# A change to a kernel

A Trainium2 kernel in Tile. Each change is traced through the code before it is run; then its result is given, and at the end why.

## The kernel

This version passes the check below. Parts that the changes do not touch are left out, as marked.

~~~python
from contextlib import ExitStack
import concourse.bass as bass
import concourse.tile as tile
from concourse import mybir
from concourse.masks import make_identity
from concourse._compat import with_exitstack
F32 = mybir.dt.float32
BF16 = mybir.dt.bfloat16
F32R = mybir.dt.float32r
FP16 = mybir.dt.float16
I32 = mybir.dt.int32
U32 = mybir.dt.uint32
# ... lines 13 to 15 left out
PSUM = bass.MemoryType.PSUM
P = 128
EPS = 1e-5
SLOPE = 0.2
E1 = 1.718281828459045
TINY = 1.0e-30
# ... lines 22 to 44 left out
):
    nc = tc.nc
    B, N, F = x.shape
    H = W.shape[0]
    K = N // P
    C = F // P
    HALF = 512
    NH = N // HALF
    KH = HALF // P
    cpool = ctx.enter_context(tc.tile_pool(name="cpool", bufs=1))
    dpool = ctx.enter_context(tc.tile_pool(name="dpool", bufs=1, space=bass.MemoryType.DRAM))
    ident = cpool.tile([P, P], F32, name="ident")
    make_identity(nc, ident)
    mhalf = cpool.tile([P, 1], F32, name="mhalf")
    nc.vector.memset(mhalf, -0.5)
    vecs = cpool.tile([P, P], F32, name="vecs")
    s3 = cpool.tile([P, C], F32, name="s3")
    t3 = cpool.tile([P, C], F32, name="t3")
# ... lines 63 to 66 left out
    a_dram = [dpool.tile([H, N], F32, name=f"a_dram_{b}") for b in range(B)]
    adj16 = [dpool.tile([N, N], BF16, name=f"adj16_{b}") for b in range(B)]
    class Casts:
        def __init__(self):
            self.b = 0
            self.mark = cpool.tile([1, 1], F32, name="mark")
# ... lines 73 to 84 left out
    F1, F2 = F + 1, F + 2
    assert K == 8
    CAPS = (6, 4, 3, 3, 3, 3, 2, 2)
    CAT = [sum(CAPS[:q]) for q in range(K)]
# ... lines 89 to 95 stand in the diff
    nc.gpsimd.affine_select(
        tri16, ones16, pattern=[[1, P]], compare_op=ALU.is_gt, fill=0.0, base=0,
        channel_multiplier=-1,
    )
    far16 = cpool.tile([P, P], BF16, name="far16")
    nc.vector.tensor_scalar(far16, ident, 2048.0, None, ALU.mult)
    iota16 = cpool.tile([P, P, K], FP16, name="iota16")
    cols = cpool.tile([P, K], F32, name="cols")
    steps6 = cpool.tile([P, max(CAPS)], F32, name="steps6")
    row8 = cpool.tile([P, NC], F32, name="row8")
    caps = cpool.tile([P, K], F32, name="caps")
    most = cpool.tile([P, K], F32, name="most")
    nc.vector.memset(most, 0.0)
    with tc.tile_pool(name="ipool", bufs=1) as ipool:
# ... lines 110 to 115 left out
        tt = ipool.tile([P, max(CAPS)], I32, name="tt")
        nc.gpsimd.iota(tt, pattern=[[P, max(CAPS)]], base=2048, channel_multiplier=0)
        nc.vector.tensor_copy(steps6, tt)
        for q in range(K):
            nc.vector.memset(row8[:, CAT[q] : CAT[q] + CAPS[q]], float(K * N + q))
            nc.vector.memset(caps[:, q : q + 1], float(P * CAPS[q]))
        zero = ipool.tile([1, N], F32, name="zero")
# ... lines 123 to 128 stand in the diff
    def mask(pool, b, nm):
        mt = pool.tile([P, K, N], BF16, tag="mt", name=f"{nm}_{b}")
        tc.keep_in_program_order(nc.sync.dma_start_transpose(mt, adj16[b]))
        return mt
    def inv_std(out_ap, var_ap, tmp_ap):
        nc.vector.tensor_scalar(tmp_ap, var_ap, EPS, None, ALU.add)
        nc.gpsimd.tensor_tensor(out_ap, tmp_ap, mhalf.to_broadcast(list(tmp_ap.shape)), ALU.pow)
# ... lines 136 to 138 left out
    al_bc = cpool.tile([P, H], F32, name="al_bc")
    om_bc = cpool.tile([P, H], F32, name="om_bc")
    neg1 = cpool.tile([P, 1], F32, name="neg1")
    WW = cpool.tile([P, C, 2 * H], F32, name="WW")
    xw = cpool.tile([P, B, K, 2 * H], F32, name="xw")
# ... lines 144 to 147 left out
    def vectors1(wp, wps):
# ... lines 149 to 163 left out
        pc = wps.tile([P, 2 * H], F32, tag="aps", name="pc")
        for fc in range(C):
            nc.tensor.matmul(pc, ones, WW[:, fc, :], start=(fc == 0), stop=(fc == C - 1))
        mc = wp.tile([P, 2 * H], F32, name="mc")
# ... lines 168 to 179 left out
    with ExitStack() as l0:
        mpool = l0.enter_context(tc.tile_pool(name="mpool", bufs=2))
        spool = l0.enter_context(tc.tile_pool(name="spool", bufs=1))
        qpool = l0.enter_context(tc.tile_pool(name="qpool", bufs=1))
# ... lines 184 to 193 left out
        with tc.tile_pool(name="apool", bufs=1) as apool, tc.tile_pool(
            name="aps", bufs=2, space=PSUM
        ) as aps, tc.tile_pool(name="aps_w", bufs=4, space=PSUM) as aps_w:
# ... lines 197 to 201 left out
            rows = apool.tile([P, P], F32, name="rows")
# ... lines 203 to 242 left out
            KK = 2
# ... lines 244 to 246 left out
                    px = aps.tile([P, KK, C, P], F32, tag="px", name=f"px0_{b}_{kk}")
# ... lines 248 to 284 left out
        with tc.tile_pool(name="bpool", bufs=1) as bpool, tc.tile_pool(
            name="bps", bufs=2, space=PSUM
        ) as bps, tc.tile_pool(name="bps_t", bufs=2, space=PSUM) as bps_t:
# ... lines 288 to 460 left out
        with tc.tile_pool(name="wk", bufs=1) as wk, tc.tile_pool(
            name="ps_a", bufs=4, space=PSUM
        ) as ps_a, tc.tile_pool(name="ps_s", bufs=2, space=PSUM) as ps_s:
# ... lines 464 to 581 left out
    def dense(arm):
        mpool = arm.enter_context(tc.tile_pool(name="mpool", bufs=2))
        xpool = arm.enter_context(tc.tile_pool(name="xpool", bufs=2))
# ... lines 585 to 591 left out
        pk = arm.enter_context(tc.tile_pool(name="pk", bufs=1))
# ... lines 593 to 595 left out
        ps_f = arm.enter_context(tc.tile_pool(name="ps_f", bufs=1, space=PSUM))
        ps_s = arm.enter_context(tc.tile_pool(name="ps_s", bufs=2, space=PSUM))
# ... lines 598 to 606 left out
                self.mv = pk.tile([P, K, 2], F32, tag="mv", name=f"mv_{b}", bufs=2)
            def elu(self, oc):
                hv = self.h[:, oc, :]
                m = pk.tile([P, N], F32, tag="hm", name=f"hm_{self.b}_{oc}", bufs=1)
                nc.scalar.activation(
                    m, hv, AF.Exp, bias=t3[:, oc : oc + 1], scale=s3[:, oc : oc + 1]
                )
                nc.vector.tensor_scalar(
                    hv, hv, s3[:, oc : oc + 1], t31[:, oc : oc + 1], ALU.mult, ALU.add
                )
                nc.vector.scalar_tensor_tensor(hv, m, 1.0, hv, ALU.min, ALU.max)
# ... lines 618 to 638 left out
                self.rs = pk.tile([P, 3, K], F32, tag="rs", name=f"rs_{self.b}", bufs=2)
# ... lines 640 to 644 left out
            def scale(self, k):
                xk = self.x[:, k, :]
                nc.vector.tensor_scalar(
                    xk, xk, self.rs[:, 1, k : k + 1], self.rs[:, 2, k : k + 1], ALU.mult, ALU.add
                )
# ... lines 650 to 666 left out
            def split(self, k):
                if k == 0:
                    self.xs = pk.tile([P, K, 2, F2], F32R, tag="xs", name=f"xs_{self.b}", bufs=1)
                    nc.vector.memset(self.xs[:, :, 0, F:F2].bitcast(F32), 1.0)
                xk = self.x[:, k, :]
                nc.scalar.copy(self.xs[:, k, 0, 0:F], xk)
                nc.vector.tensor_tensor(
                    self.xs[:, k, 1, 0:F], xk, self.xs[:, k, 0, 0:F].bitcast(F32), ALU.subtract
                )
            def total(self):
                b = self.b
                t = pk.tile([P, 4, F], F32, tag="hm", name=f"t_{b}", bufs=1)
# ... lines 679 to 683 left out
                self.X = pk.tile([P, F], F32, tag="X", name=f"X_{b}", bufs=2)
                nc.scalar.copy(self.X, px)
                self.deg = pk.tile([P, K], F32, tag="deg", name=f"deg_{b}", bufs=2)
            def mask(self, it):
                self.mr[it] = pk.tile([P, K, P], F32R, tag="mr", name=f"mr_{self.b}_{it}", bufs=2)
                nc.gpsimd.dma_start(self.mr[it], self.mt[:, :, it * P : (it + 1) * P])
# ... lines 690 to 701 left out
                    self.S[it // 2] = pk.tile([P, 2, F], F32, tag="S", name=f"S_{b}_{it}", bufs=6)
# ... lines 703 to 724 left out
            def spread(self):
                e = pk.tile([P, H, K], F32, tag="e", name=f"e_{self.b}", bufs=2)
                nc.scalar.activation(
                    e, self.f[:, :, 0:H].rearrange("p k h -> p h k"), AF.Exp, scale=1.0 - SLOPE
                )
                pb = ps_s.tile([H * K, P], F32, tag="s", name=f"pA_{self.b}")
                nc.tensor.transpose(pb, e.rearrange("p h k -> p (h k)"), ident)
                ar = pk.tile([H * K, P], F32, tag="ar", name=f"ar_{self.b}", bufs=2)
                nc.scalar.copy(ar, pb)
                nc.sync.dma_start(a_dram[self.b].rearrange("h (k p) -> (h k) p", p=P), ar)
            def rows(self, h):
                self.A[h] = pk.tile([P, N], F32, tag="A", name=f"A_{self.b}_{h}", bufs=3)
                nc.sync.dma_start(self.A[h], a_dram[self.b][h].partition_broadcast(P))
# ... lines 738 to 742 left out
            def weights(self, h, hf, k):
                w = pk.tile([P, HALF], F32, tag="w", name=f"w_{self.b}_{h}_{hf}_{k}", bufs=2 * K)
                half = slice(hf * HALF, (hf + 1) * HALF)
                nc.vector.scalar_tensor_tensor(
                    w, self.A[h][:, half], self.ce[:, 0, k, h : h + 1], self.mt[:, k, half],
                    ALU.max, ALU.mult,
                )
                self.w[h, hf, k] = w
# ... lines 751 to 773 left out
            def turn(self):
                pt = ps_g.tile([P, C, P], F32, tag="t", name=f"pt_{self.nm}")
                for fc in range(C):
                    nc.tensor.transpose(pt[:, fc, :], self.s[:, fc * P : (fc + 1) * P], ident)
                self.sT = pk.tile([P, C, P], F32, tag="sT", name=f"sT_{self.nm}", bufs=3)
                nc.scalar.copy(self.sT, pt)
# ... lines 780 to 851 left out
        graphs = [Graph(b) for b in range(B)]
        first = side(graphs[0])
# ... lines 854 to 862 left out
        units = [(g, h, hf) for g in graphs for h in range(H) for hf in range(NH)]
        last, pv, ready = None, None, None
        for u, (g, h, hf) in enumerate(units):
# ... lines 866 to 894 left out
        last.mix()
        last.turn()
        last.linear(pv)
        epilogue(last.g, last.h, last.it // 2, pv)
# ... lines 899 to 911 stand in the diff
                self.S, self.mr, self.xc, self.mc, self.A, self.w = ({} for _ in range(6))
                self.pz, self.pm = {}, {}
            def load_mask(self):
                b = self.b
                if b in ready1:
                    self.mt = ready1[b]
# ... lines 918 to 925 stand in the diff
                nc.sync.dma_start(self.h, h_dram[b])
                self.mv = pk.tile([P, 2, K], F32, tag="mv", name=f"mv_{b}", bufs=2)
            def load_x(self):
# ... lines 929 to 945 stand in the diff
                    for kk in range(min(k, K)):
                        nc.tensor.matmul(
                            pp[:, k, :], ones16, self.act[:, kk, :],
                            start=(kk == 0), stop=(k == K and kk == K - 1),
                        )
                    if k < K:
# ... lines 952 to 971 stand in the diff
                nc.vector.tensor_tensor(
# ... lines 973 to 1015 stand in the diff
                self.A[it] = pk.tile([P, H, P], F32, tag="A", name=f"A_{self.b}_{it}", bufs=3)
# ... lines 1017 to 1078 stand in the diff
                    xk, xk, AF.Identity, bias=self.rs[:, 2, k : k + 1], scale=self.rs[:, 1, k : k + 1]
                )
# ... lines 1081 to 1095 stand in the diff
                nc.scalar.activation(
                    self.e, self.f[:, :, 0:H].rearrange("p k h -> p h k"), AF.Exp, scale=1.0 - SLOPE
                )
            def table(self):
# ... lines 1100 to 1129 stand in the diff
                for k in range(K):
                    lhsT = self.mr[it][:, k, :]
                    for part in (0, 1) if k < K - 1 else (1, 0):
                        n = F2 if part == 0 else F
                        nc.tensor.matmul(
                            pm[:, 0:n], lhsT, self.xs[:, k, part, 0:n],
                            start=(k == 0 and part == 0), stop=(k == K - 1 and part == 0),
# ... lines 1137 to 1169 stand in the diff
                self.g, self.it, self.hp = g, it, hp
                self.nm = f"{g.b}_{it}_{hp}"
            def addends(self):
                h = self.hp * HP
                self.v2 = pk.tile([P, HP, F], F32, tag="v", name=f"v_{self.nm}", bufs=4)
# ... lines 1175 to 1180 left out
            def gather(self, hh):
                if hh == 0:
                    self.pu = ps_u.tile([P, HP, 512], F32, tag="u", name=f"pu_{self.nm}")
                g, h = self.g, self.hp * HP + hh
                cs = range(CAT[self.it], CAT[self.it] + CAPS[self.it])
                for c in cs:
                    nc.tensor.matmul(
                        self.pu[:, hh, 0:F1], g.w[c][:, h, :], g.xc[c][:, 0:F1],
                        start=(c == cs[0]), stop=(c == cs[-1]),
# ... lines 1190 to 1207 stand in the diff
                for hh in range(HP):
                    for fc in range(C):
                        nc.tensor.transpose(
                            self.pt[:, hh, fc, :], self.s[:, hh, fc * P : (fc + 1) * P], ident
                        )
            def turned(self):
                self.sT = pk.tile([P, HP, C, P], F32, tag="sT", name=f"sT_{self.nm}", bufs=2)
                nc.scalar.copy(self.sT, self.pt)
            def linear(self):
                self.pv = ps_v.tile([P, HP, F], F32, tag="v", name=f"pv_{self.nm}")
                for hh in range(HP):
                    for fc in range(C):
                        nc.tensor.matmul(
                            self.pv[:, hh, :], self.sT[:, hh, fc, :],
                            W1s[:, fc, self.hp * HP + hh, :],
                            start=(fc == 0), stop=(fc == C - 1),
                        )
# ... lines 1225 to 1231 stand in the diff
                if self.hp == 0:
                    g.acc = pk.tile([P, HP, F], F32, tag="acc", name=f"acc_{nm}", bufs=2)
                    nc.vector.scalar_tensor_tensor(g.acc, self.m, 1.0, v, ALU.min, ALU.max)
                    return
# ... lines 1236 to 1240 left out
                st = pk.tile([P, 6], F32, tag="ost", name=f"ost_{nm}", bufs=2)
                self.mv = pk.tile([P, 2], F32, tag="omv", name=f"omv_{nm}", bufs=4)
                nc.vector.bn_stats(st, o)
                nc.vector.bn_aggr(self.mv, st)
                self.rs = pk.tile([P, 3], F32, tag="ors", name=f"ors_{nm}", bufs=4)
                nc.vector.tensor_scalar(self.rs[:, 0:1], self.mv[:, 1:2], EPS, None, ALU.add)
# ... lines 1247 to 1310 stand in the diff
        def do(n, *steps):
# ... lines 1312 to 1386 stand in the diff
    flag = cpool.tile([P, 1], I32, name="flag")
    nc.vector.tensor_reduce(over[:, 0:1], over, AX.X, ALU.max)
    nc.vector.tensor_copy(flag, over[:, 0:1])
# ... lines 1390 to 1400 left out
def kernel(**inputs):
# ... lines 1402 to 1407 left out
    arrays, args = {}, []
    for name in _INS:
        a = _np.ascontiguousarray(inputs[name])
        arrays[f"in_{name}_dram"] = a
        args.append(
            nc.dram_tensor(
# ... lines 1414 to 1416 left out
    for i, (shape, dtype) in enumerate(_OUTS):
        dt = _mybir.dt.from_np(_np.dtype(dtype))
        args.append(nc.dram_tensor(f"out_{i}_dram", shape, dt, kind="ExternalOutput").ap())
# ... lines 1420 to 1424 left out
~~~

## The check

Each version is built for the chip and then run in the instruction-level simulator with its race detector on. The run must end, and the outputs must be finite and agree with the reference within bounds. A version can fail by a data race, a semaphore race, a deadlock, NaN or inf, wrong values, a read of memory that it has not written, or a refusal by the build. The simulator fills memory that was never written with NaN and refuses most reads of bytes that still belong to an earlier tile. Tile gives a tile its slot at its first write; tiles of one tag take their slots in the order in which the code first writes them, while other ready work may be reordered; a deadlock over slots is found when the kernel is built. The race detector takes semaphore waits and drains, with what follows from them, as order. Queue order serves between TensorE's matmuls and transposes, except in the row-tile case below; on another engine it does not order a compute instruction's write after an earlier compute instruction's read, whatever the distance. It also counts as data races, when nothing orders them, two engines on one PSUM bank and 32-partition quadrant, reads included; two matmuls from different row tiles of one tiling mode into one bank and quadrant; and two Pool instructions in which different Q7 cores both read or both write the same 16 partitions, the cores being counted from each operand's start partition. A wait on an engine's compute instruction covers its earlier compute instructions. Most reads of SBUF or PSUM bytes last written under another tensor's name are refused, padding included.

## Change 1, to the kernel above

~~~diff
--- before.py
+++ after.py
@@ -89,7 +89,7 @@
     NC = sum(CAPS)
     XW = F1 + 2 * H
     xe_dram = [dpool.tile([N + 1, XW], F32, name=f"xe_dram_{i}") for i in range(2)]
-    mt_dram = [dpool.tile([N + 1, N], BF16, name=f"mt_dram_{i}") for i in range(2)]
+    mt_dram = [dpool.tile([N + 1, N], BF16, name=f"mt_dram_{i}") for i in range(3)]
     ones16 = cpool.tile([P, P], BF16, name="ones16")
     nc.vector.memset(ones16, 1.0)
     tri16 = cpool.tile([P, P], BF16, name="tri16")
@@ -123,6 +123,7 @@
         nc.vector.memset(zero, 0.0)
         for i in range(2):
             nc.gpsimd.dma_start(xe_dram[i][N : N + 1, :], zero[:, 0:XW])
+        for i in range(3):
             nc.gpsimd.dma_start(mt_dram[i][N : N + 1, :], zero)
     m1 = ExitStack()
     m1pool = m1.enter_context(tc.tile_pool(name="m1pool", bufs=1))
@@ -899,13 +900,22 @@
     t31 = cpool.tile([P, C], F32, name="t31")
     nc.vector.tensor_scalar(t31, t3, 1.0, None, ALU.add)
     with ExitStack() as l1:
-        xpool = l1.enter_context(tc.tile_pool(name="x1pool", bufs=2))
+        xpool = l1.enter_context(tc.tile_pool(name="x1pool", bufs=3))
         hpool = l1.enter_context(tc.tile_pool(name="hpool", bufs=1))
         pk = l1.enter_context(tc.tile_pool(name="pk", bufs=1))
         ps_u = l1.enter_context(tc.tile_pool(name="ps_u", bufs=2, space=PSUM))
         ps_t = l1.enter_context(tc.tile_pool(name="ps_t", bufs=1, space=PSUM))
         ps_v = l1.enter_context(tc.tile_pool(name="ps_v", bufs=1, space=PSUM))
         ps_s = l1.enter_context(tc.tile_pool(name="ps_s", bufs=2, space=PSUM))
+        TW = P + 2 * H
+        IW = pk.tile([P, C, TW], F32, name="IW")
+        for oc in range(C):
+            nc.vector.tensor_copy(IW[:, oc, 0:P], ident)
+        nc.vector.tensor_copy(IW[:, :, P:TW], WW)
+        ial_bc = pk.tile([P, H], F32, name="ial_bc")
+        nc.vector.tensor_scalar(ial_bc, al_bc, 0.0, TINY, ALU.is_equal, ALU.mult)
+        nc.vector.tensor_tensor(ial_bc, ial_bc, al_bc, ALU.add)
+        nc.vector.reciprocal(ial_bc, ial_bc)
         class Graph:
             def __init__(self, b):
                 self.b = b
@@ -918,8 +928,11 @@
                 else:
                     self.mt = m1pool.tile([P, K, N], BF16, tag="mt", name=f"mt1_{b}")
                     nc.sync.dma_start_transpose(self.mt, adj16[b])
-                self.rw = pk.tile([P, K, N], BF16, tag="rw", name=f"rw_{b}", bufs=1)
-                nc.sync.dma_start(self.rw, adj16[b].rearrange("(q p) j -> p q j", p=P))
+            def load_rows(self, hf):
+                self.rw = pk.tile([P, KH, N], BF16, tag="rw", name=f"rw_{self.b}_{hf}", bufs=1)
+                nc.sync.dma_start(
+                    self.rw, adj16[self.b].rearrange("(q p) j -> p q j", p=P)[:, hf * KH : (hf + 1) * KH]
+                )
             def load_h(self):
                 b = self.b
                 self.h = hpool.tile([P, C, N], F32, tag="h", name=f"h_{b}")
@@ -929,17 +942,20 @@
                 b = self.b
                 self.x = xpool.tile([P, K, XW], F32, tag="x", name=f"x1_{b}")
                 nc.sync.dma_start(self.x[:, :, 0:F], x[b].rearrange("(k p) f -> p k f", p=P))
-            def counts(self):
-                self.pc = ps_s.tile([P, K, K], F32, tag="s", name=f"pc_{self.b}")
+            def counts(self, hf):
+                self.pc = ps_s.tile([P, K, KH], F32, tag="s", name=f"pc_{self.b}_{hf}")
                 for k in range(K):
-                    for q in range(K):
+                    for q in range(KH):
                         nc.tensor.matmul(
                             self.pc[:, k, q : q + 1], self.rw[:, q, k * P : (k + 1) * P],
                             ones16[:, 0:1], start=True, stop=True,
                         )
-            def used(self):
-                self.act = pk.tile([P, K, K], BF16, tag="act", name=f"act_{self.b}", bufs=2)
-                nc.vector.tensor_scalar(self.act, self.pc, 1.0, None, ALU.min)
+            def used(self, hf):
+                if hf == 0:
+                    self.act = pk.tile([P, K, K], BF16, tag="act", name=f"act_{self.b}", bufs=2)
+                nc.vector.tensor_scalar(
+                    self.act[:, :, hf * KH : (hf + 1) * KH], self.pc, 1.0, None, ALU.min
+                )
             def places(self):
                 self.pp = pp = ps_s.tile([P, K + 1, K], F32, tag="s", name=f"pp_{self.b}")
                 for k in range(K + 1):
@@ -952,20 +968,19 @@
                         nc.tensor.matmul(pp[:, k, :], tri16, self.act[:, k, :], start=(k == 0), stop=False)
                         nc.tensor.matmul(pp[:, k, :], far16, self.act[:, k, :], start=False, stop=True)
             def placed(self):
-                b = self.b
-                pos = pk.tile([P, K + 1, K], F32, tag="pos", name=f"pos_{b}", bufs=1)
-                nc.scalar.copy(pos, self.pp)
-                nc.vector.tensor_tensor(most, most, pos[:, K, :], ALU.max)
+                b, pp = self.b, self.pp
+                nc.vector.tensor_tensor(most, most, pp[:, K, :], ALU.max)
                 pi = pk.tile([P, K, K], I32, tag="pi", name=f"pi_{b}", bufs=1)
-                nc.vector.tensor_copy(pi, pos[:, 0:K, :])
+                nc.vector.tensor_copy(pi, pp[:, 0:K, :])
                 nc.vector.tensor_scalar(pi, pi, P - 1, None, ALU.bitwise_and)
+                pos = pk.tile([P, K, K], F32, tag="pos", name=f"pos_{b}", bufs=1)
+                nc.vector.tensor_tensor(pos, pp[:, 0:K, :], pi, ALU.subtract)
                 self.r16 = pk.tile([P, K, K], FP16, tag="r16", name=f"r16_{b}", bufs=2)
                 nc.vector.tensor_copy(self.r16, pi.rearrange("p k q -> p q k"))
-                nc.vector.tensor_tensor(pos[:, 0:K, :], pos[:, 0:K, :], pi, ALU.subtract)
                 n = max(CAPS)
                 t = pk.tile([P, K * K, n], F32, tag="pt", name=f"ptt_{b}", bufs=1)
                 nc.vector.tensor_tensor(
-                    t, pos[:, 0:K, :].rearrange("p k q -> p (k q)").unsqueeze(2).to_broadcast([P, K * K, n]),
+                    t, pos.rearrange("p k q -> p (k q)").unsqueeze(2).to_broadcast([P, K * K, n]),
                     steps6.unsqueeze(1).to_broadcast([P, K * K, n]), ALU.is_equal,
                 )
                 self.t16 = pk.tile([P, K, K * n], FP16, tag="t16", name=f"t16_{b}", bufs=1)
@@ -973,43 +988,51 @@
                     self.t16, t.rearrange("p (k q) n -> p k (q n)", k=K),
                     cols.unsqueeze(2).to_broadcast([P, K, K * n]), ALU.mult,
                 )
-                self.oh = pk.tile([P, K, P, K], FP16, tag="rw", name=f"oh_{b}", bufs=1)
             def mark(self, q):
+                if q % KH == 0:
+                    self.oh = pk.tile([P, KH, P, K], FP16, tag="rw", name=f"oh_{self.b}_{q}", bufs=1)
                 nc.vector.tensor_tensor(
-                    self.oh[:, q], iota16, self.r16[:, q, :].unsqueeze(1).to_broadcast([P, P, K]),
+                    self.oh[:, q % KH], iota16, self.r16[:, q, :].unsqueeze(1).to_broadcast([P, P, K]),
                     ALU.is_equal,
                 )
-            def pick(self):
-                self.pl = ps_s.tile([P, NC], F32, tag="s", name=f"pl_{self.b}")
+            def pick(self, hf):
+                qs = range(hf * KH, (hf + 1) * KH)
+                c0 = CAT[qs[0]]
+                self.pl = ps_s.tile([P, NC], F32, tag="s", name=f"pl_{self.b}_{hf}")
                 n = max(CAPS)
-                for q in range(K):
+                for q in qs:
                     for k in range(K):
                         nc.tensor.matmul(
-                            self.pl[:, CAT[q] : CAT[q] + CAPS[q]],
-                            self.oh[:, q, :, k], self.t16[:, k, q * n : q * n + CAPS[q]],
+                            self.pl[:, CAT[q] - c0 : CAT[q] - c0 + CAPS[q]],
+                            self.oh[:, q % KH, :, k], self.t16[:, k, q * n : q * n + CAPS[q]],
                             start=(k == 0), stop=(k == K - 1),
                         )
             def store_mask(self):
                 nc.sync.dma_start(
-                    mt_dram[self.b % 2][0:N, :].rearrange("(k p) i -> p k i", p=P), self.mt
-                )
-            def indices(self):
+                    mt_dram[self.b % 3][0:N, :].rearrange("(k p) i -> p k i", p=P), self.mt
+                )
+            def indices(self, hf):
                 b = self.b
-                self.ix = pk.tile([P, NC], U32, tag="ix", name=f"ix_{b}", bufs=2)
-                self.im = pk.tile([P, NC], U32, tag="im", name=f"im_{b}", bufs=2)
-                nc.vector.tensor_scalar(self.ix, self.pl, float(N), None, ALU.add)
-                nc.vector.scalar_tensor_tensor(self.im, self.pl, float(K), row8, ALU.mult, ALU.add)
+                if hf == 0:
+                    self.ix = pk.tile([P, NC], U32, tag="ix", name=f"ix_{b}", bufs=2)
+                    self.im = pk.tile([P, NC], U32, tag="im", name=f"im_{b}", bufs=2)
+                cs = slice(0, CAT[KH]) if hf == 0 else slice(CAT[KH], NC)
+                pl = self.pl[:, 0 : cs.stop - cs.start]
+                nc.vector.tensor_scalar(self.ix[:, cs], pl, float(N), None, ALU.add)
+                nc.vector.scalar_tensor_tensor(
+                    self.im[:, cs], pl, float(K), row8[:, cs], ALU.mult, ALU.add
+                )
             def fetch_rows(self, c):
-                self.xc[c] = pk.tile([P, XW], F32, tag="xc", name=f"xc_{self.b}_{c}", bufs=17)
+                self.xc[c] = pk.tile([P, XW], F32, tag="xc", name=f"xc_{self.b}_{c}", bufs=15)
                 nc.gpsimd.indirect_dma_start(
                     out=self.xc[c], out_offset=None, in_=xe_dram[self.b % 2],
                     in_offset=bass.IndirectOffsetOnAxis(ap=self.ix[:, c : c + 1], axis=0),
                 )
             def fetch_mask(self, c):
-                self.mc[c] = pk.tile([P, P], BF16, tag="mc", name=f"mc_{self.b}_{c}", bufs=17)
+                self.mc[c] = pk.tile([P, P], BF16, tag="mc", name=f"mc_{self.b}_{c}", bufs=15)
                 nc.gpsimd.indirect_dma_start(
                     out=self.mc[c], out_offset=None,
-                    in_=mt_dram[self.b % 2].rearrange("n (q i) -> (n q) i", i=P),
+                    in_=mt_dram[self.b % 3].rearrange("n (q i) -> (n q) i", i=P),
                     in_offset=bass.IndirectOffsetOnAxis(ap=self.im[:, c : c + 1], axis=0),
                 )
             def rows(self, it):
@@ -1017,62 +1040,67 @@
                 nc.sync.dma_start(
                     self.A[it], a_dram[self.b][:, it * P : (it + 1) * P].partition_broadcast(P)
                 )
-            def weights(self, c):
+            def larger(self, c):
                 it = max(q for q in range(K) if CAT[q] <= c)
                 w = self.w[c] = pk.tile([P, H, P], F32, tag="w", name=f"w_{self.b}_{c}", bufs=12)
-                xc = self.xc[c]
                 for h in range(H):
-                    nc.vector.tensor_scalar(
-                        w[:, h, :], self.A[it][:, h, :], xc[:, F1 + h : F1 + h + 1],
-                        xc[:, F1 + H + h : F1 + H + h + 1], ALU.mult, ALU.max,
-                    )
-                nc.vector.tensor_tensor(
-                    w, w, self.mc[c].unsqueeze(1).to_broadcast([P, H, P]), ALU.mult
-                )
-            def elu(self, oc):
-                hv = self.h[:, oc, :]
-                m = pk.tile([P, N], F32, tag="hm", name=f"hm_{self.b}_{oc}", bufs=1)
+                    nc.scalar.mul(w[:, h, :], self.A[it][:, h, :], self.xc[c][:, F1 + h : F1 + h + 1])
+            def weights(self, c):
+                for h in range(H):
+                    nc.vector.scalar_tensor_tensor(
+                        self.w[c][:, h, :], self.w[c][:, h, :],
+                        self.xc[c][:, F1 + H + h : F1 + H + h + 1], self.mc[c], ALU.max, ALU.mult,
+                    )
+            def exps(self, oc, hf):
+                hv = self.h[:, oc, hf * HALF : (hf + 1) * HALF]
+                self.m = pk.tile([P, HALF], F32, tag="hm", name=f"hm_{self.b}_{oc}_{hf}", bufs=2)
                 nc.scalar.activation(
-                    m, hv, AF.Exp, bias=t3[:, oc : oc + 1], scale=s3[:, oc : oc + 1]
+                    self.m, hv, AF.Exp, bias=t3[:, oc : oc + 1], scale=s3[:, oc : oc + 1]
                 )
                 nc.scalar.activation(
                     hv, hv, AF.Identity, bias=t31[:, oc : oc + 1], scale=s3[:, oc : oc + 1]
                 )
-                nc.vector.scalar_tensor_tensor(hv, m, 1.0, hv, ALU.min, ALU.max)
+            def elu(self, oc, hf):
+                hv = self.h[:, oc, hf * HALF : (hf + 1) * HALF]
+                nc.vector.scalar_tensor_tensor(hv, self.m, 1.0, hv, ALU.min, ALU.max)
             def turn(self, k):
-                pz = self.pz[k] = ps_s.tile([P, F], F32, tag="s", name=f"pz_{self.b}_{k}")
+                pz = self.pz[k] = ps_s.tile([P, C, TW], F32, tag="s", name=f"pz_{self.b}_{k}")
                 for oc in range(C):
-                    nc.tensor.transpose(
-                        pz[:, oc * P : (oc + 1) * P], self.h[:, oc, k * P : (k + 1) * P], ident
+                    nc.tensor.matmul(
+                        pz[:, oc, :], self.h[:, oc, k * P : (k + 1) * P], IW[:, oc, :],
+                        start=True, stop=True,
                     )
             def residual(self, k):
+                if k == 0:
+                    self.fs = pk.tile([P, K, C, 2 * H], F32, tag="fs", name=f"fs_{self.b}", bufs=2)
+                    self.mv = pk.tile([P, 2, K], F32, tag="mv", name=f"mv_{self.b}", bufs=2)
                 xk = self.x[:, k, 0:F]
                 nc.vector.tensor_tensor_reduce(
-                    out=xk, in0=self.pz[k], in1=xk, scale=1.0, scalar=0.0,
+                    out=xk, in0=self.pz[k][:, :, 0:P], in1=xk.rearrange("p (c f) -> p c f", c=C),
+                    scale=1.0, scalar=0.0,
                     op0=ALU.add, op1=ALU.add, accum_out=self.mv[:, 0, k : k + 1],
                 )
-            def shares1(self):
-                self.pf = ps_s.tile([P, K, 2 * H], F32, tag="s", name=f"pf_{self.b}")
-                for k in range(K):
-                    for oc in range(C):
-                        nc.tensor.matmul(
-                            self.pf[:, k, :], self.h[:, oc, k * P : (k + 1) * P], WW[:, oc, :],
-                            start=(oc == 0), stop=(oc == C - 1),
-                        )
-            def means(self):
-                nc.vector.tensor_scalar(self.mv[:, 0], self.mv[:, 0], -1.0 / F, None, ALU.mult)
-                for k in range(K):
-                    d = pk.tile([P, F], BF16, tag="d", name=f"d_{self.b}_{k}", bufs=2)
+                nc.vector.tensor_copy(self.fs[:, k], self.pz[k][:, :, P:TW])
+            def means(self, hf):
+                mn = self.mv[:, 0, hf * KH : (hf + 1) * KH]
+                nc.vector.tensor_scalar(mn, mn, -1.0 / F, None, ALU.mult)
+            def squares(self, hf):
+                for k in range(hf * KH, (hf + 1) * KH):
+                    d = pk.tile([P, F], BF16, tag="d", name=f"d_{self.b}_{k}", bufs=1)
                     nc.scalar.activation(
                         d, self.x[:, k, 0:F], AF.Square, bias=self.mv[:, 0, k : k + 1], scale=1.0,
                         accum_out=self.mv[:, 1, k : k + 1],
                     )
+            def spans(self):
+                self.rs = pk.tile([P, 3, K], F32, tag="rs", name=f"rs_{self.b}", bufs=2)
+                nc.vector.tensor_scalar(
+                    self.rs[:, 0, :], self.mv[:, 1], 1.0 / F, EPS, ALU.mult, ALU.add
+                )
+                nc.gpsimd.tensor_tensor(
+                    self.rs[:, 1, :], self.rs[:, 0, :], mhalf.to_broadcast([P, K]), ALU.pow
+                )
             def norm(self):
-                self.rs = pk.tile([P, 3, K], F32, tag="rs", name=f"rs_{self.b}", bufs=2)
-                rs = self.rs
-                nc.vector.tensor_scalar(self.mv[:, 1], self.mv[:, 1], 1.0 / F, None, ALU.mult)
-                inv_std(rs[:, 1, :], self.mv[:, 1, :], rs[:, 0, :])
-                nc.vector.tensor_tensor(rs[:, 2, :], self.mv[:, 0], rs[:, 1, :], ALU.mult)
+                nc.vector.tensor_tensor(self.rs[:, 2, :], self.mv[:, 0], self.rs[:, 1, :], ALU.mult)
             def scale(self, k):
                 xk = self.x[:, k, 0:F]
                 nc.scalar.activation(
@@ -1081,15 +1109,17 @@
             def factors(self):
                 b = self.b
                 self.f = pk.tile([P, K, 2 * H], F32, tag="f", name=f"f_{b}", bufs=2)
-                nc.vector.tensor_tensor(self.f, self.pf, xw[:, b], ALU.add)
+                nc.vector.tensor_tensor(self.f, self.fs[:, :, 0], xw[:, b], ALU.add)
+                nc.vector.tensor_tensor(self.f, self.f, self.fs[:, :, 1], ALU.add)
                 nc.vector.tensor_tensor(
                     self.f, self.f, self.rs[:, 1].unsqueeze(2).to_broadcast([P, K, 2 * H]), ALU.mult
                 )
                 nc.vector.tensor_tensor(
                     self.f, self.f, fb_bc.unsqueeze(1).to_broadcast([P, K, 2 * H]), ALU.add
                 )
-                f2 = self.f[:, :, H : 2 * H]
                 nc.vector.memset(self.x[:, :, F : F + 1], 1.0)
+            def raised(self):
+                b, f2 = self.b, self.f[:, :, H : 2 * H]
                 nc.scalar.activation(self.x[:, :, F1 : F1 + H], f2, AF.Exp)
                 nc.scalar.activation(self.x[:, :, F1 + H : XW], f2, AF.Exp, scale=SLOPE)
                 self.e = pk.tile([P, H, K], F32, tag="e", name=f"e_{b}", bufs=2)
@@ -1100,30 +1130,38 @@
                 nc.sync.dma_start(
                     xe_dram[self.b % 2][0:N, :].rearrange("(k p) w -> p k w", p=P), self.x
                 )
-            def split(self, k):
+            def high(self, k):
                 if k == 0:
                     self.xs = pk.tile([P, K, 2, F2], F32R, tag="xs", name=f"xs_{self.b}", bufs=1)
+                nc.scalar.copy(self.xs[:, k, 0, 0:F], self.x[:, k, 0:F])
+            def low(self, k):
+                if k == 0:
                     nc.vector.memset(self.xs[:, :, 0, F:F2].bitcast(F32), 1.0)
-                xk = self.x[:, k, 0:F]
-                nc.scalar.copy(self.xs[:, k, 0, 0:F], xk)
                 nc.vector.tensor_tensor(
-                    self.xs[:, k, 1, 0:F], xk, self.xs[:, k, 0, 0:F].bitcast(F32), ALU.subtract
+                    self.xs[:, k, 1, 0:F], self.x[:, k, 0:F], self.xs[:, k, 0, 0:F].bitcast(F32),
+                    ALU.subtract,
                 )
             def total(self):
                 b = self.b
-                px = ps_s.tile([P, F], F32, tag="s", name=f"pX_{b}")
+                px = self.px = ps_s.tile([P, F], F32, tag="s", name=f"pX_{b}")
                 for k in range(K):
                     for part in range(2):
                         nc.tensor.matmul(
                             px, ones_r, self.xs[:, k, part, 0:F],
                             start=(k == 0 and part == 0), stop=(k == K - 1 and part == 1),
                         )
+            def totalled(self):
+                b = self.b
                 self.X = pk.tile([P, F], F32, tag="X", name=f"X_{b}", bufs=2)
-                nc.scalar.copy(self.X, px)
+                nc.scalar.copy(self.X, self.px)
                 self.deg = pk.tile([P, K], F32, tag="deg", name=f"deg_{b}", bufs=2)
+                self.q = pk.tile([P, K, H], F32, tag="q", name=f"q_{b}", bufs=2)
             def mask(self, it):
                 self.mr[it] = pk.tile([P, K, P], F32R, tag="mr", name=f"mr_{self.b}_{it}", bufs=3)
-                nc.gpsimd.dma_start(self.mr[it], self.mt[:, :, it * P : (it + 1) * P])
+                nc.gpsimd.dma_start(
+                    self.mr[it],
+                    mt_dram[self.b % 3][0:N, it * P : (it + 1) * P].rearrange("(k p) i -> p k i", p=P),
+                )
             def neighbours(self, it):
                 b = self.b
                 pm = self.pm[it] = ps_s.tile([P, F2], F32, tag="s", name=f"pm_{b}_{it}")
@@ -1137,33 +1175,34 @@
                         )
             def summed(self, it):
                 b, pm = self.b, self.pm[it]
-                self.S[it] = pk.tile([P, F], F32, tag="S", name=f"S_{b}_{it}", bufs=K + 1)
+                self.S[it] = pk.tile([P, F], F32, tag="S", name=f"S_{b}_{it}", bufs=6)
                 nc.vector.scalar_tensor_tensor(self.S[it], pm[:, 0:F], E1, self.X, ALU.mult, ALU.add)
-                nc.scalar.copy(self.deg[:, it : it + 1], pm[:, F:F1])
-            def shares(self):
-                b = self.b
-                r = pk.tile([P, 2, K], F32, tag="r", name=f"r_{b}", bufs=2)
-                nc.vector.tensor_scalar(r[:, 0], self.deg, E1, float(N), ALU.mult, ALU.add)
+                nc.vector.tensor_copy(self.deg[:, it : it + 1], pm[:, F:F1])
+            def shares(self, lo, hi):
+                b, part, n = self.b, slice(lo, hi), hi - lo
+                r = pk.tile([P, 2, n], F32, tag=f"r{n}", name=f"r_{b}_{lo}", bufs=2)
+                nc.vector.tensor_scalar(r[:, 0], self.deg[:, part], E1, float(N), ALU.mult, ALU.add)
                 nc.vector.reciprocal(r[:, 0], r[:, 0])
-                nc.vector.tensor_scalar(r[:, 1], self.deg, 0.0, None, ALU.is_equal)
-                q = pk.tile([P, K, H], F32, tag="q", name=f"q_{b}", bufs=2)
-                self.q = q
+                nc.vector.tensor_scalar(r[:, 1], self.deg[:, part], 0.0, None, ALU.is_equal)
+                q = self.q[:, part]
                 nc.vector.tensor_tensor(
                     q,
-                    r[:, 1].unsqueeze(2).to_broadcast([P, K, H]),
-                    al_bc.unsqueeze(1).to_broadcast([P, K, H]),
+                    r[:, 1].unsqueeze(2).to_broadcast([P, n, H]),
+                    al_bc.unsqueeze(1).to_broadcast([P, n, H]),
                     ALU.mult,
                 )
-                nc.vector.tensor_tensor(q, q, om_bc.unsqueeze(1).to_broadcast([P, K, H]), ALU.add)
+                nc.vector.tensor_tensor(q, q, om_bc.unsqueeze(1).to_broadcast([P, n, H]), ALU.add)
                 nc.vector.tensor_tensor(
-                    q, q, r[:, 0].unsqueeze(2).to_broadcast([P, K, H]), ALU.mult
+                    q, q, r[:, 0].unsqueeze(2).to_broadcast([P, n, H]), ALU.mult
                 )
             def spread(self):
-                pb = ps_s.tile([H * K, P], F32, tag="s", name=f"pA_{self.b}")
-                nc.tensor.transpose(pb, self.e.rearrange("p h k -> p (h k)"), ident)
-                ar = pk.tile([H * K, P], F32, tag="ar", name=f"ar_{self.b}", bufs=2)
-                nc.scalar.copy(ar, pb)
-                nc.sync.dma_start(a_dram[self.b].rearrange("h (k p) -> (h k) p", p=P), ar)
+                self.pb = ps_s.tile([H * K, P], F32, tag="s", name=f"pA_{self.b}")
+                nc.tensor.transpose(self.pb, self.e.rearrange("p h k -> p (h k)"), ident)
+            def spreaded(self):
+                self.ar = pk.tile([H * K, P], F32, tag="ar", name=f"ar_{self.b}", bufs=2)
+                nc.scalar.copy(self.ar, self.pb)
+            def store_rows(self):
+                nc.sync.dma_start(a_dram[self.b].rearrange("h (k p) -> (h k) p", p=P), self.ar)
         HP = 2
         class Unit:
             def __init__(self, g, it, hp):
@@ -1190,18 +1229,23 @@
                     )
             def share(self):
                 g, it, h0 = self.g, self.it, self.hp * HP
-                self.s = pk.tile([P, HP, F], F32, tag="s", name=f"s_{self.nm}", bufs=2)
+                self.s = pk.tile([P, HP, F], F32, tag="s", name=f"s_{self.nm}", bufs=3)
                 for hh in range(HP):
                     nc.scalar.mul(self.s[:, hh], g.S[it], g.q[:, it, h0 + hh : h0 + hh + 1])
+            def sums(self):
+                self.z = pk.tile([P, HP], F32, tag="z", name=f"z_{self.nm}", bufs=3)
+                h0 = self.hp * HP
+                nc.vector.scalar_tensor_tensor(
+                    self.z, self.pu[:, :, F], TINY, ial_bc[:, h0 : h0 + HP], ALU.max, ALU.mult
+                )
+            def invert(self):
+                nc.vector.reciprocal(self.z, self.z)
             def mix(self):
-                nm, h0, s = self.nm, self.hp * HP, self.s
-                z = pk.tile([P, HP], F32, tag="z", name=f"z_{nm}", bufs=3)
-                nc.vector.tensor_scalar(z, self.pu[:, :, F], TINY, None, ALU.max)
-                nc.vector.reciprocal(z, z)
-                nc.vector.tensor_tensor(z, z, al_bc[:, h0 : h0 + HP], ALU.mult)
+                s = self.s
                 for hh in range(HP):
                     nc.vector.scalar_tensor_tensor(
-                        s[:, hh], self.pu[:, hh, 0:F], z[:, hh : hh + 1], s[:, hh], ALU.mult, ALU.add
+                        s[:, hh], self.pu[:, hh, 0:F], self.z[:, hh : hh + 1], s[:, hh],
+                        ALU.mult, ALU.add,
                     )
             def turn(self):
                 self.pt = ps_t.tile([P, HP, C, P], F32, tag="t", name=f"pt_{self.nm}")
@@ -1225,7 +1269,7 @@
             def add(self):
                 nc.vector.tensor_tensor(self.v2, self.pv, self.v2, ALU.add)
             def exps(self):
-                self.m = pk.tile([P, HP, F], F32, tag="m", name=f"m_{self.nm}", bufs=1)
+                self.m = pk.tile([P, HP, F], F32, tag="m", name=f"m_{self.nm}", bufs=2)
                 nc.scalar.activation(self.m, self.v2, AF.Exp, bias=neg1, scale=1.0)
             def sum(self):
                 g, it, nm, v = self.g, self.it, self.nm, self.v2
@@ -1247,64 +1291,79 @@
             def power(self):
                 if self.hp == 1:
                     nc.gpsimd.tensor_tensor(self.rs[:, 1:2], self.rs[:, 0:1], mhalf, ALU.pow)
+            def offset(self):
+                if self.hp == 1:
+                    nc.vector.scalar_tensor_tensor(
+                        self.rs[:, 2:3], self.mv[:, 0:1], -1.0, self.rs[:, 1:2], ALU.mult, ALU.mult
+                    )
             def close(self):
-                if self.hp == 0:
-                    return
-                rs, o = self.rs, self.o
-                nc.vector.scalar_tensor_tensor(
-                    rs[:, 2:3], self.mv[:, 0:1], -1.0, rs[:, 1:2], ALU.mult, ALU.mult
-                )
-                nc.scalar.activation(o, o, AF.Identity, bias=rs[:, 2:3], scale=rs[:, 1:2])
-                nc.sync.dma_start(out[self.g.b, self.it * P : (self.it + 1) * P, :], o)
+                if self.hp == 1:
+                    nc.scalar.activation(
+                        self.o, self.o, AF.Identity, bias=self.rs[:, 2:3], scale=self.rs[:, 1:2]
+                    )
+            def store(self):
+                if self.hp == 1:
+                    nc.sync.dma_start(out[self.g.b, self.it * P : (self.it + 1) * P, :], self.o)
         NU = K * (H // HP)
+        EARLY = 27
         def side(g):
-            first = {n: [] for n in range(-NU, 2 * NU)}
-            after = {n: [] for n in range(-NU, 2 * NU)}
-            def each(f, n):
-                return lambda: f(n)
-            after[-2] += [g.load_mask]
-            after[-1] += [g.load_h]
-            first[2] += [g.counts]
-            after[2] += [g.used, each(g.elu, 0)]
-            first[3] += [g.places]
-            after[3] += [g.load_x, g.placed, each(g.elu, 1)]
+            early, first, after = ({n: [] for n in range(-EARLY, NU)} for _ in range(3))
+            def each(f, *n):
+                return lambda: f(*n)
+            def turned(n, f, then, *args):
+                first[n] += [each(f, *args)]
+                early[n + 1] += [each(then, *args)]
+            after[-27] += [g.load_mask]
+            after[-26] += [each(g.load_rows, 0)]
+            after[-25] += [g.load_h]
+            after[-23] += [g.store_mask, each(g.load_rows, 1)]
+            turned(-24, g.counts, g.used, 0)
+            turned(-20, g.counts, g.used, 1)
+            turned(-19, g.places, g.placed)
+            for q in range(K):
+                early[(-17, -17, -16, -15, -11, -11, -10, -10)[q]] += [each(g.mark, q)]
+            turned(-12, g.pick, g.indices, 0)
+            turned(-9, g.pick, g.indices, 1)
+            for n in range(2 * C):
+                after[-23 + n] += [each(g.exps, n // 2, n % 2)]
+                early[-22 + n] += [each(g.elu, n // 2, n % 2)]
+            after[-19] += [g.load_x]
+            for k, n in enumerate((-17, -16, -15, -15, -14, -14, -13, -13)):
+                turned(n, g.turn, g.residual, k)
+            early[-13] += [each(g.means, 0)]
+            after[-13] += [each(g.squares, 0)]
+            early[-11] += [each(g.means, 1)]
+            after[-11] += [each(g.squares, 1)]
+            early[-10] += [g.spans]
+            early[-9] += [g.norm, g.factors]
+            after[-9] += [g.raised]
             for k in range(K):
-                first[4 + k // 2] += [each(g.turn, k)]
-                after[4 + k // 2] += [each(g.residual, k)]
-            after[5] += [g.store_mask]
-            for q in range(K):
-                after[4 + q // 3] += [each(g.mark, q)]
-            after[7] += [g.means, g.norm]
-            first[8] += [g.pick, g.shares1]
-            after[8] += [g.indices, g.factors]
-            for k in range(K):
-                after[8] += [each(g.scale, k)]
-            after[8] += [g.table]
-            first[9] += [g.spread]
-            for k in range(K):
-                after[9 + k // 4] += [each(g.split, k)]
-            first[11] += [g.total]
-            for it, n in enumerate((11, 12, 12, 13, 13, 14, 14, 15)):
-                first[n] += [each(g.neighbours, it)]
-                after[n] += [each(g.summed, it)]
-            after[15] += [g.shares]
-            for it, n in enumerate((6, 7, 8, 11, 12, 12, 13, 13)):
+                after[-9 + k // 4] += [each(g.scale, k)]
+            after[-7] += [g.table]
+            turned(-8, g.spread, g.spreaded)
+            after[-7] += [g.store_rows]
+            for k, n in enumerate((-7, -7, -7, -6, -6, -6, -5, -5)):
+                after[n] += [each(g.high, k)]
+                early[n + 1] += [each(g.low, k)]
+            turned(-3, g.total, g.totalled)
+            for it, n in enumerate((-2, -2, -1, 0, 4, 5, 6, 7)):
+                turned(n, g.neighbours, g.summed, it)
+            for n, lo, hi in ((-1, 0, 2), (2, 2, 4), (8, 4, K)):
+                early[n] += [each(g.shares, lo, hi)]
+            for it, n in enumerate((-6, -5, -4, -1, 0, 1, 2, 5)):
                 after[n] += [each(g.mask, it)]
             for it in range(K):
-                cs = list(range(CAT[it], CAT[it] + CAPS[it]))
-                half = (len(cs) + 1) // 2
-                for j, part in enumerate((cs[:half], cs[half:])):
+                for j, part in enumerate(halves(it)):
                     for c in part:
-                        after[NU - 6 + 2 * it + j] += [each(g.fetch_mask, c), each(g.fetch_rows, c)]
-                after[NU - 5 + 2 * it] += [each(g.rows, it)]
-            return first, after
-        def made(g, n):
-            it, j = divmod(n - (NU - 3), 2)
-            if 0 <= it < K:
-                cs = list(range(CAT[it], CAT[it] + CAPS[it]))
-                half = (len(cs) + 1) // 2
-                for c in (cs[:half], cs[half:])[j]:
-                    g.weights(c)
+                        after[-5 + 2 * it + j] += [each(g.fetch_mask, c), each(g.fetch_rows, c)]
+                        after[-3 + 2 * it + j] += [each(g.larger, c)]
+                        early[-2 + 2 * it + j] += [each(g.weights, c)]
+                after[-5 + 2 * it] += [each(g.rows, it)]
+            return early, first, after
+        def halves(it):
+            cs = list(range(CAT[it], CAT[it] + CAPS[it]))
+            half = (len(cs) + 1) // 2
+            return cs[:half], cs[half:]
         graphs = [Graph(b) for b in range(B)]
         units = [Unit(g, it, hp) for g in graphs for it in range(K) for hp in range(H // HP)]
         sides = [side(g) for g in graphs]
@@ -1312,75 +1371,32 @@
             if 0 <= n < len(units):
                 for step in steps:
                     getattr(units[n], step)()
-        def stand(part, b, i):
-            for s, at in ((b + 2, i - NU), (b + 1, i), (b, NU + i)):
-                if s < B:
-                    for step in sides[s][part][at]:
-                        step()
+        def stand(part, n):
+            for g in reversed(graphs):
+                for step in sides[g.b][part].get(n - NU * g.b, ()):
+                    step()
         with tc.manual_schedule():
-            g = graphs[0]
-            for step in (g.load_mask, g.load_h, g.load_x, g.counts, g.used, g.places, g.placed):
-                step()
-            for q in range(K):
-                g.mark(q)
-            for step in (g.pick, g.indices, g.store_mask):
-                step()
-            for it in range(3):
-                g.mask(it)
-            for oc in range(C):
-                g.elu(oc)
-            for k in range(K):
-                g.turn(k)
-                g.residual(k)
-            for step in (g.shares1, g.means, g.norm, g.factors):
-                step()
-            for k in range(K):
-                g.scale(k)
-            g.table()
-            g.spread()
-            for it in range(2):
-                for c in range(CAT[it], CAT[it] + CAPS[it]):
-                    g.fetch_mask(c)
-                    g.fetch_rows(c)
-                g.rows(it)
-            for k in range(K):
-                g.split(k)
-            g.total()
-            for it in range(K):
-                g.neighbours(it)
-                g.summed(it)
-                if it + 3 < K:
-                    g.mask(it + 3)
-            g.shares()
-            for c in range(CAT[2], CAT[3]):
-                g.fetch_mask(c)
-                g.fetch_rows(c)
-            g.rows(2)
-            if B > 1:
-                graphs[1].load_mask()
-                graphs[1].load_h()
-            for n in (NU - 3, NU - 2, NU - 1):
-                made(g, n)
-            for n in range(len(units) + 6):
-                b, i = divmod(n, NU)
-                do(n - 3, "add")
-                do(n - 2, "turned")
-                do(n - 4, "power")
-                do(n, "addends")
-                if n < len(units):
+            for n in range(-EARLY, len(units) + 9):
+                do(n - 2, "turn", "turned")
+                if 0 <= n < len(units):
                     units[n].gather(0)
                     units[n].gather(1)
-                do(n - 2, "linear")
-                stand(0, b, i)
-                do(n - 1, "mix", "turn")
-                for s, at in ((b + 1, i), (b, NU + i)):
-                    if s < B:
-                        made(graphs[s], at)
-                do(n - 3, "exps")
+                do(n - 1, "sums")
+                do(n - 4, "add")
+                do(n - 1, "invert")
+                do(n - 7, "offset")
+                do(n - 1, "mix")
+                do(n - 4, "exps")
+                stand(0, n)
                 do(n, "share")
-                do(n - 3, "sum")
-                do(n - 5, "close")
-                stand(1, b, i)
+                do(n - 3, "linear")
+                stand(1, n)
+                do(n - 4, "sum")
+                stand(2, n)
+                do(n - 2, "addends")
+                do(n - 5, "power")
+                do(n - 7, "close")
+                do(n - 8, "store")
     m1.close()
     over = cpool.tile([P, K], F32, name="over")
     nc.vector.tensor_tensor(over, most, caps, ALU.is_gt)
~~~

### Trace

1. Hunks, in order.
- `mt_dram` goes from 2 to 3 buffers, and a third zero row is written.
- `x1pool` goes to 3 bufs. `IW` (identity beside `WW`) and `ial_bc` are new.
- `rw`/`oh` (tag `rw`, bufs=1) are halved to KH=4. `counts`, `used`, `mark`, `pick` and `indices` run per half.
- `placed` reads PSUM directly. `mask` reads `mt_dram`.
- `weights` splits into `larger` plus `weights`. `elu` splits into `exps` plus `elu`.
- `turn` becomes a matmul with `IW`, and `fs` replaces `pf`.
- Readers of `ps_s` tiles move one stage later, into `early`.
- Bufs: `S` 9 to 6, `xc`/`mc` 17 to 15, `s` 2 to 3, `m` 1 to 2, `d` 2 to 1.
- `sums`, `invert`, `offset` and `store` are new unit steps. The prologue is replaced by stages from -27.

2. Sizes. F=256 gives C=2, and K=8, N=1024. H is not printed; H=4 is taken, so NU=16, XW=265, TW=136, NC=26. PSUM: `pu` is 4096 bytes, two banks, times 2; `pt` is one bank; `pv` is one; `ps_s` is two. The total is 8. `pz` is 2·136·4=1088 bytes, within one bank. Each `oc` matmul is its own start/stop group on disjoint columns, and nothing accumulates, so the Trainium skill's rule that a first matmul clears the whole bank's bits does no harm.

3. Can `ps_s` (bufs=2) run out, since readers come at `early[n+1]`? A stage that writes three such tiles would block for good if the readers of the first two depend on work behind the third write. `first` stages modulo 16:
- `counts` 8 and 12, `places` 13, `pick` 4 and 7;
- turns 15, 0, 1, 1, 2, 2, 3, 3;
- `spread` 8, `total` 13;
- neighbours 14, 14, 15, 0, 4, 5, 6, 7.

The tallies are 0:2, 1:2, 2:2, 3:2, 4:2, 5:1, 6:1, 7:2, 8:2, 12:1, 13:2, 14:2, 15:2. None reaches three, and `stand(0, n)` precedes `stand(1, n)`.

4. Tag `rw`, one slot. For graph b: `load_rows(0)` after[-26], `counts` -24; `load_rows(1)` after[-23], `counts` -20; marks 0..3 early -17..-15, `pick(0)` -12; marks 4..7 early -11, -10, `pick(1)` -9. Graph b+1's `load_rows(0)` falls at graph b's after[-10], one stage before `pick(1)`. Is this a cycle? The sync DMA waits for `pick(1)` on TensorE. `pick(1)` needs `oh`, whose marks are written by early -10, `t16` from -18, and a `ps_s` slot freed by vector work of early -10. None of these needs a sync DMA issued after the blocked one: A rows for the gathers in between were requested several stages earlier, and `store` feeds only later vector work. The waiting load starts once `pick(1)` ends; its reader comes at -8. This closes provided other engines' work is not held behind the sync wait.

5. Other rings.
- `mr` bufs=3: masks at -6, -5, -4, -1, 0, 1, 2, 5 against neighbours at -2, -2, -1, 0, 4, 5, 6, 7. Mask 3 follows neighbour 0, mask 6 (2) follows neighbour 3 (0), and mask 7 (5) follows neighbour 4.
- `xc` bufs=15: at it=2 live are 6+4+3=13; at it=1, 2+6+4=12.
- `w` bufs=12: at most 6+4=10.
- `S` bufs=6: at most 4 live when `S[7]` is written at early 8.
- `xs`: next graph's at 9, after neighbour 7 at 7.
- `h`: next load at -9, last `turn` at -13.
- `x` bufs=3: a fourth load at 29, while the unit steps that read it, `addends` and `sum`, end at 19.

6. DRAM rotation. `store_mask` is at -23, and `b % 3` repeats 48 stages later, at 25. The readers `fetch_mask` (to after[10]) and `mask` (to 5) are done. `xe_dram` repeats at 25 and its reads end at 10. Row N of all three buffers is zeroed by `for i in range(3)`, with the F32 to BF16 cast on GpSimd, where the Trainium skill puts casting DMAs. `mask` also casts BF16 to F32R on `nc.gpsimd`, and its `(k p) i -> p k i` layout matches the store.

7. Values in the selection chain. `act` is allocated at hf=0 and its halves are written at -23 and -19, before `places`. `pick(1)` has c0=CAT[4]=16 and writes columns 0..9; `indices(1)` uses cs=16..26, so `pl` has 10 columns and `row8[:, cs]` matches. `pos = pp - pi` equals the old in-place subtraction.

8. Statistics order. Residuals k=0..7 land at early -16, -15, -14, -14, -13, -13, -12, -12. `means(0)` at early -13 needs k≤3 and `means(1)` at early -11 needs k=4..7. Squares follow at after -13 and -11, `spans` at -10, `norm` and `factors` at -9, `scale` at -9 and -8, `table` at -7. `fs` is summed over both `oc`, reproducing `pf`. `load_h` still makes an `mv` tile that nothing writes, so it gets no slot; `residual` replaces it at k=0.

9. Is `residual` legal? in0 is PSUM and in1 SBUF, so one PSUM tensor input. `out=xk` is [P,256] while the inputs are [P,2,128]: equal counts and order. Whether the builder demands equal shapes is not printed; this stays a modest risk.

10. Weights: `larger` gives A·xc, then `ALU.max, ALU.mult` with `mc`: the old expression. `larger` follows `fetch_rows` by two stages, `weights` by three, and gather at 2·it follows early -1+2·it.

11. Units. z = max(sum,TINY)/al, inverted to al/max(sum,TINY): same value. For n: `turn` n-2 comes after `mix` at n-1; `linear` n-3 after `turned`; `add` n-4 after `linear` and after `addends` at its own +2. `s` bufs=3 and `sT` bufs=2 cover the lives. `pv` is read by `add` before the next `linear`. `q` parts: early -1 (it 0,1), 2 (2,3), 8 (4..7), each after its `summed` and before its `share`. `o`'s own ring is left out. Last `store` falls at len+7, inside len+9.

12. Space: x +8480, `rw` -8192, `xc` -2176, `mc` -512, `S` -3072, `d` -512, `IW` +1088, `s` +2048, `m` +2048, `fs` +1024: a few hundred bytes up. The total cannot be formed.

13. Weighing: no certain fault is found. The riskiest access is the early write of `rw` against `oh`; it closes because `pick(1)` depends on nothing behind that DMA. Remaining doubts are a stricter slot order in the builder, the mixed shapes in `residual`, and space. The forecast is a pass.

Verdict before the run: it passes the check (chance of passing: 72 in 100).

### Result

The version passed the check. It also gave the right result on a Trainium2 chip.

## Why change 1 passed

A near version read memory that it had not written, or went out of bounds:

~~~text
RuntimeError: Attempt to read data for sbuf tensor q_0_5849 (id: 882) accessed memory that's potentially conflicting with
  - sm_14_4868 (line 481, id: 745)
~~~

From that version to this one:

~~~diff
--- before.py
+++ after.py
@@ -1385,9 +1385,9 @@
                 do(n - 4, "add")
                 do(n - 1, "invert")
-                do(n - 6, "offset")
+                do(n - 7, "offset")
                 do(n - 1, "mix")
                 do(n - 4, "exps")
+                stand(0, n)
                 do(n, "share")
-                stand(0, n)
                 do(n - 3, "linear")
                 stand(1, n)
~~~

The order most easily broken is between `shares` and `share`. `shares(4, K)` sits in `early[8]` and writes `self.q[:, part]` for it=4..7, while `share` for unit n reads `g.q[:, it, ...]` with it = n // 2, taking H=4 and so two units per it. Unit 8 thus first reads `q[:, 4]` in the very stage that writes it. The other parts have slack: it=0,1 are written at -1 and first read at 0, and it=2,3 are written at 2 and first read at 4.

Here `stand(0, n)` comes before `do(n, "share")`, and `early[8]` holds `summed(7)` before `shares(4, K)`.

The near version had `do(n, "share")` first, so no earlier writer of those q columns existed in the program. The tile already had its slot from `shares(0, 2)`, but columns 4..7 still belonged to `sm_14_4868`. The message names `q_0_5849` against that tile; that unit 8 made the read is likely, as the message does not name it. The moved `offset` touches `rs`, not `q`.

The rule comes from the check's statement and the message: the simulator refuses most reads of bytes that still belong to an earlier tile. The chip run also gave the right result.

The trace in hindsight. The forecast was right. Step 11 decides it: q parts at early -1, 2 and 8, "each after its `summed` and before its `share`". That is true, but the line that makes it so for unit 8, `stand(0, n)` before `do(n, "share")`, is not quoted, and step 13 ranks `rw` riskiest instead.

Step 11 is false in "same value": where al is 0, `ial_bc` makes it TINY, so z ends as TINY/max(sum, TINY), not 0.

The slot and bank counts recount correctly; step 12's listed items sum to +224 bytes. H=4 is a guess, as step 2 admits, and `o`'s ring is left out. The pass settles the doubts over mixed shapes in `residual`, the `rw` slot and space.

To carry over. When a software-pipelined schedule splits a producer into parts placed per stage, find the part whose first reader falls in the same stage, and check that the stage's code issues the writer before the reader.
